# A change to a kernel

A Trainium2 kernel in Tile. Each change is traced through the code before it is run; then its result is given, and at the end why.

## The inputs

From the reference program:

~~~python
kernel_name = 'mk_adj_preln_d4_adj_128_f2ca2a'
~~~

The reference program's inputs, by name, type and shape:

~~~text
x: float32 [64, 256, 128]
adj: float32 [64, 256, 256]
L0_gnn_W: float32 [128, 128]
L0_gnn_b: float32 [128]
L1_gnn_att_w: float32 [256]
L1_gnn_att_b: float32 []
L2_gnn_W1: float32 [256, 128]
L2_gnn_b1: float32 [128]
L2_gnn_g1: float32 [128]
L2_gnn_be1: float32 [128]
L2_gnn_W2: float32 [256, 128]
L2_gnn_b2: float32 [128]
L2_gnn_g2: float32 [128]
L2_gnn_be2: float32 [128]
L3_gnn_ws0: float32 [128, 128]
L3_gnn_bs0: float32 [128]
L3_gnn_wd0: float32 [128, 128]
L3_gnn_bd0: float32 [128]
L3_gnn_wn0: float32 [128, 128]
L3_gnn_bn0: float32 [128]
L3_gnn_wu0: float32 [384, 128]
L3_gnn_bu0: float32 [128]
L3_gnn_ws1: float32 [128, 128]
L3_gnn_bs1: float32 [128]
L3_gnn_wd1: float32 [128, 128]
L3_gnn_bd1: float32 [128]
L3_gnn_wn1: float32 [128, 128]
L3_gnn_bn1: float32 [128]
L3_gnn_wu1: float32 [384, 128]
L3_gnn_bu1: float32 [128]
L3_gnn_ws2: float32 [256, 128]
L3_gnn_bs2: float32 [128]
L3_gnn_wd2: float32 [256, 128]
L3_gnn_bd2: float32 [128]
L3_gnn_wn2: float32 [256, 128]
L3_gnn_bn2: float32 [128]
L3_gnn_wu2: float32 [384, 128]
L3_gnn_bu2: float32 [128]
L3_gnn_ws3: float32 [384, 128]
L3_gnn_bs3: float32 [128]
L3_gnn_wd3: float32 [384, 128]
L3_gnn_bd3: float32 [128]
L3_gnn_wn3: float32 [384, 128]
L3_gnn_bn3: float32 [128]
L3_gnn_wu3: float32 [384, 128]
L3_gnn_bu3: float32 [128]
~~~

## The kernel

This version passes the check below. Parts that the changes do not touch are left out, as marked.

~~~python
from contextlib import ExitStack
import concourse.bass as bass
import concourse.tile as tile
from concourse import mybir
from concourse._compat import with_exitstack
from concourse.masks import make_identity
F32 = mybir.dt.float32
AF = mybir.ActivationFunctionType
ALU = mybir.AluOpType
AX = mybir.AxisListType
BF16 = mybir.dt.bfloat16
FP16 = mybir.dt.float16
P = 128
N = 256
NC = N // P
D = 128
GI = 8
GS = 4
IB, NIB = 32, 8
JB, NJB = 86, 3
NQ = P // IB
NT = NIB * NJB
NF = NC * NJB
CAP = 128
TB = 4
TE = 6
GAPL, GAPM, GAPE, SETL = 0.4, 0.2, 0.15, 1.0
MSGS = 4
LN_EPS = 1e-5
DEG_EPS = 1e-6
MIN_NORM = 1e-15
U_MAX = 1.0 - 2.0**-23
L2_EPS = 1e-12
SIG_MIN, SIG_MAX = -87.0, 43.0
TINY = 1e-12
def in_turn(main, side):
    got, live = [None, None], [main, side]
    while any(live):
        for n in (0, 0, 1):
            if live[n] is not None:
                try:
                    next(live[n])
                except StopIteration as e:
                    got[n], live[n] = e.value, None
    return got
class Graph:
    pass
class Clock:
    WINDOW, FED = 3.4133, 0.36
    AFTER = {"vector": 0.034, "scalar": 0.034, "gpsimd": 0.07, "tensor": 0.055, "sync": 0.06}
    SETS = {AF.Exp: "natural_log_exp_and_others", AF.Ln: "natural_log_exp_and_others"}
    SETS |= {AF.Gelu: "gelu_and_others", AF.Tanh: "gelu_and_others"}
    def __init__(self, tc):
        self.tc, self.nc = tc, tc.nc
        self.free, self.written, self.read = {}, {}, {}
        self.now = self.end = 0.0
        self.set = self.first = self.kind = None
        self.window, self.fed, self.full = self.WINDOW, 0.0, True
    def __getattr__(self, name):
        return Engine(self, name, getattr(self.nc, name))
    def since(self, time):
        self.end = self.now = max(self.end, time)
    def cost(self, engine, name, begin, out, args, kw):
        def columns(x):
            n = 1
            for k in x.shape[1:]:
                n *= k
            return n
# ... lines 69 to 116 left out
                self.fed, self.window = 0.0, self.window + self.WINDOW
            self.fed += fed * n * rows * wide / P**2
            return (busy, ends) if self.full else (2 * busy, 1.6 * ends)
        return 0.45, self.LANDING
    def could(self, time, engine, functions):
        other = functions and functions != self.set
        return max(time, self.free.get(engine, 0.0)) + (SETL if other else 0.0)
    LANDING = 2.5
    fill = None
    def keep_warm(self, begin):
        lhsT, rhs, out = self.fill
        gap = begin - self.free.get("tensor", 0.0)
        n = int((gap - GAPM) / GAPE) if gap > GAPL and begin > 100 else 0
        if self.read.get(out.name, (0.0, None))[0] > self.free.get("tensor", 0.0):
            n = 0
        for _ in range(n):
            self.tc.keep_in_program_order(
                self.nc.tensor.matmul(out, lhsT=lhsT, rhs=rhs, start=False, stop=False, skip_group_check=True)
            )
            self.fed += rhs.shape[1]
    def took(self, engine, name, args, kw):
        out = kw.get("out", args[0] if args else None)
        outs = [x for x in (out, kw.get("accum_out")) if x is not None]
        tiles = [x for x in (*args, *kw.values()) if hasattr(x, "shape") and hasattr(x, "name")]
        begin = max(self.now, self.free.get(engine, 0.0))
        after = self.AFTER[engine]
        for x in tiles:
            end, by = self.written.get(x.name, (0.0, None))
            if by != engine or engine in ("vector", "scalar") and x not in outs:
                begin = max(begin, end + after)
        for x in outs:
            end, by = self.read.get(x.name, (0.0, None))
            if by != engine:
                begin = max(begin, end + after)
        if engine == "tensor" and self.fill:
            self.keep_warm(begin)
        busy, ends = self.cost(engine, name, begin, out, args, kw)
        self.free[engine] = begin + busy
        for x in tiles:
            self.read[x.name] = begin + ends, engine
        for x in outs:
            self.written[x.name] = begin + ends, engine
        return begin + ends
class Engine:
    def __init__(self, clock, name, engine):
        self.clock, self.name, self.engine = clock, name, engine
    def __getattr__(self, op):
        f = getattr(self.engine, op)
        def issue(*args, **kw):
            c = self.clock
            func = kw.get("func", args[2] if self.name == "scalar" and len(args) > 2 else None)
            c.first = c.first or (self.name, c.SETS.get(func))
            c.end = max(c.end, c.took(self.name, op, args, kw))
            return c.tc.keep_in_program_order(f(*args, **kw))
        return issue
class Sparse:
    def __init__(self, ctx, tc, w, most):
        self.tc, self.nc, self.w, self.most = tc, tc.nc, w, most
        self.const = ctx.enter_context(tc.tile_pool(name="const", bufs=1))
        self.nc = self.clock = Clock(tc)
        self.sb = ctx.enter_context(tc.tile_pool(name="sb", bufs=2))
        psum = bass.MemoryType.PSUM
        self.free = {"ps": 7, "psa": 1}
        for name, bufs in self.free.items():
            setattr(self, name, ctx.enter_context(tc.tile_pool(name=name, bufs=bufs, space=psum)))
        self.free |= {"msg": MSGS, "pre": 3}
        self.closed = dict.fromkeys(self.free, 0.0)
    def t(self, name, shape, bufs=None, dtype=F32):
        return self.sb.tile(shape, dtype, tag=name, name=name, bufs=bufs)
    def bank(self, pool, shape=(P, NC, N)):
        yield from self.take(pool.name)
        return pool.tile(list(shape), F32, tag="bank", name="bank")
    def take(self, name):
        while self.free[name] == 0:
            self.clock.since(self.closed[name])
            yield
        self.free[name] -= 1
    def close(self, pool):
        self.give(pool.name)
    def give(self, name):
        self.free[name] += 1
        self.closed[name] = self.clock.end
    def c(self, name, shape, dtype=F32):
        return self.const.tile(shape, dtype, tag=name, name=name)
    def column(self, name, src, out=None):
        if out is None:
            out = self.c(name, [P, 1])
        self.nc.sync.dma_start(out=out, in_=src.rearrange("(p o) -> p o", o=1))
        return out
    def row(self, name, src, out=None):
        if out is None:
            out = self.c(name, [P, src.shape[0]])
        self.nc.sync.dma_start(out=out, in_=src.rearrange("(o f) -> o f", o=1).broadcast_to([P, src.shape[0]]))
        return out
    def matrix(self, name, src, pool=None):
        k = src.shape[0] // P
        out = (pool or self.const).tile([P, k, src.shape[1]], F32, tag=name, name=name)
        self.nc.sync.dma_start(out=out, in_=src.rearrange("(k p) n -> p k n", p=P))
        return out
    def full(self, name, shape, value):
        out = self.c(name, shape)
        self.nc.vector.memset(out, value)
        return out
    def mm(self, out, pairs):
        for n, (lhsT, rhs) in enumerate(pairs):
            self.nc.tensor.matmul(out, lhsT=lhsT, rhs=rhs, start=n == 0, stop=n == len(pairs) - 1)
    def pow(self, out, base, exponent):
        self.nc.gpsimd.tensor_tensor(out, base, exponent, ALU.pow)
    def rsqrt(self, out, base, least, op=ALU.add):
        self.nc.gpsimd.tensor_scalar(out, base, least, None, op)
        self.pow(out, out, self.mhalf[:, : out.shape[1]])
    def dot(self, out, a, b):
        junk = self.t("junk", [P, D], bufs=1)
        self.nc.vector.tensor_tensor_reduce(
            out=junk, in0=a, in1=b, scale=1.0, scalar=0.0, op0=ALU.mult, op1=ALU.add, accum_out=out
        )
    @staticmethod
    def over(row, n):
        return row.rearrange("p (o d) -> p o d", o=1).to_broadcast([P, n, row.shape[1]])
    @staticmethod
    def along(col, n):
        return col.rearrange("p (k o) -> p k o", o=1).to_broadcast([P, col.shape[1], n])
    @staticmethod
    def width(j):
        return min(JB, N - j * JB)
    def ready(self, n, part):
        return self.left[part] >= n and all(self.left[other] > n - k for other, k in self.behind[part])
    def at(self, n, part):
        times = [self.when.get((other, n - k), 0.0) for other, k in [(part, 1)] + self.behind[part]]
        return max(times)
    def leave(self, n, part):
        self.left[part] = n + 1
        self.when[part, n] = self.clock.end
    def together(self, n, pieces):
        ends = []
        def piece(one):
            yield from one
            ends.append(self.clock.end)
        self.live += [[self.clock.end, n, "", piece(one), None] for one in pieces]
        while len(ends) < len(pieces):
            yield
        self.clock.since(max(ends))
    def enter(self, n, old, new):
        while not self.ready(n, new):
            yield
        self.leave(n, old)
        self.clock.since(self.at(n, new))
        yield
    def setup(self):
# ... lines 266 to 297 left out
        self.pagg = self.psa.tile([P, 2, NC, D], F32, tag="pagg", name="pagg")
        nc.vector.memset(self.pagg, 0.0)
        self.clock.fill = self.identb, self.off[:, 0], self.pagg[:, 1].rearrange("p c d -> p (c d)")
    def products(self):
# ... lines 302 to 304 left out
        pt = self.ps.tile([P, 2, D], F32, tag="bank", name="bank")
# ... lines 306 to 309 left out
        pb = self.ps.tile([P, 4], F32, tag="bank", name="bank")
# ... lines 311 to 321 left out
        pq = self.ps.tile([P, D], F32, tag="bank", name="bank")
# ... lines 323 to 329 left out
        self.w1g = self.c("w1g", [P, 2, D])
        nc.vector.tensor_tensor(self.w1g, w1, self.over(g1, 2), ALU.mult)
    def fold(self):
        nc, w = self.nc, self.w
# ... lines 334 to 336 left out
        def matrix(at, src):
            k = src.shape[0] // P
            out = room[:, at : at + src.shape[0]].rearrange("p (k n) -> p k n", k=k)
            nc.sync.dma_start(out=out, in_=src.rearrange("(k p) n -> p k n", p=P))
            return out
        for n in range(4):
# ... lines 343 to 353 left out
            yield
            for m, (s, part) in enumerate((("s", 0), ("d", 2), ("n", 1))):
                turn += 1
                raw = matrix((6 + turn % 2 * 3) * P, w[f"L3_gnn_w{s}{n}"])
# ... lines 358 to 399 left out
    def setup_lanes(self):
# ... lines 401 to 405 left out
        for c in range(NC):
            cols = slice(c * P, (c + 1) * P)
            nc.vector.tensor_tensor(off[:, c, cols], off[:, c, cols], identb, ALU.subtract)
        self.off = off
        self.anew = self.c("anew", [P, NF * JB], BF16)
# ... lines 411 to 417 left out
        for q in range(1, NQ):
            cols = slice(q * IB, (q + 1) * IB)
            nc.gpsimd.affine_select(
                out=incl[:, cols],
                in_=incl[:, cols],
                pattern=[[0, IB]],
                compare_op=ALU.is_ge,
# ... lines 425 to 436 left out
        nc.vector.memset(lane1[P - IB :], 1.0)
        self.lane1 = self.over(lane1, NJB)
        self.pos = []
        for n in range(2):
            pos = self.c(f"pos{n}", [P, NF, P], BF16)
            nc.vector.memset(pos, 0.0)
            for f in range(NF):
                for q in range(NQ):
                    rows = slice(q * IB, (q + 1) * IB)
                    nc.vector.tensor_copy(pos[rows, f, P - IB :], identb[rows, rows])
            self.pos.append(pos)
        self.entries = self.c("entries", [P, NJB, NIB, 2 * IB + 1])
        nc.gpsimd.memset(self.entries, 0.0)
        self.tiny = self.full("tiny", [P, 1], TINY)
        self.table = self.c("table", [P, NIB, NJB, D])
        self.folded = False
    def norm_scale(self, x, name):
        nc = self.nc
        st = self.t("lnst" + name, [P, NC, 6])
        mv = self.t("lnmv" + name, [P, NC, 2])
        for c in range(NC):
            nc.vector.bn_stats(st[:, c, :], x[:, c, :])
            yield
        for c in range(NC):
            nc.vector.bn_aggr(mv[:, c, :], st[:, c, :])
            yield
        rs = self.t("lnrs" + name, [P, NC])
        yield
        self.rsqrt(rs, mv[:, :, 1], LN_EPS)
        yield
        return mv[:, :, 0], rs
    def pre_norm(self, x, name, extra=0, bufs=(1, 1)):
        nc = self.nc
        h = self.t("h" + name, [P, NC, D + extra], bufs=bufs[0])
        if extra:
            nc.gpsimd.memset(h[:, :, D : D + 1], 1.0)
            yield
        mean, rs = yield from self.norm_scale(x, name)
        nb = self.t("lnnb" + name, [P, NC])
        nc.vector.scalar_tensor_tensor(nb, mean, -1.0, rs, ALU.mult, ALU.mult)
        yield
        for c in range(NC):
            nc.scalar.activation(h[:, c, :D], x[:, c, :], AF.Relu, bias=nb[:, c : c + 1], scale=rs[:, c : c + 1])
            yield
        yield
        pt = yield from self.bank(self.ps, (P, N))
        for c in range(NC):
            nc.tensor.transpose(pt[:, c * P : (c + 1) * P], h[:, c, :D], self.ident)
        yield
        hT = self.t("hT" + name, [P, N], bufs=bufs[1])
        nc.scalar.copy(hT, pt)
        yield
        self.close(self.ps)
        yield
        return h, hT
    def adjacency(self, n, g):
        nc = self.nc
        adj = g.adj
        g.nrm = self.t("nrm", [P, NC])
        nc.vector.tensor_reduce(g.nrm, adj, AX.X, ALU.add, apply_absolute_value=True)
        yield
        self.rsqrt(g.nrm, g.nrm, DEG_EPS)
        yield
        pt = yield from self.bank(self.ps)
        for c in range(NC):
            for k in range(NC):
                nc.tensor.transpose(pt[:, k, c * P : (c + 1) * P], adj[:, c, k * P : (k + 1) * P], self.ident)
        yield
        g.adjT = self.t("adjT", [P, NC, N], bufs=3)
        nc.scalar.copy(g.adjT, pt)
        yield
        self.close(self.ps)
        yield
        g.diag = self.t("diag", [P, NC], bufs=8)
        for c in range(NC):
            self.dot(g.diag[:, c : c + 1], adj[:, c, c * P : (c + 1) * P], self.ident)
            yield
        inv = g.inv = self.t("inv", [P, 2 * NC], bufs=6)
        for a, of in enumerate((adj, g.adjT)):
            for c in range(NC):
                junk = self.t("junka", [P, N], bufs=1)
                k = a * NC + c
                nc.scalar.activation(junk, of[:, c, :], AF.Square, accum_out=inv[:, k : k + 1])
                yield
        self.rsqrt(inv, inv, L2_EPS**2, ALU.max)
        yield
    def scaled(self, n, g):
        nc = self.nc
        pb = yield from self.bank(self.ps)
        for a in range(2):
            for c in range(NC):
                k = a * NC + c
                nc.tensor.transpose(pb[:, a, c * P : (c + 1) * P], g.inv[:, k : k + 1].to_broadcast([P, P]), self.ident)
        yield
        binv = self.t("binv", [P, 2, N], bufs=1)
        nc.scalar.copy(binv, pb)
        yield
        self.close(self.ps)
        yield
        g.adjn = self.t("adjn", [P, NC, N])
        nc.gpsimd.tensor_tensor(g.adjn, g.adjT, self.over(binv[:, 0, :], NC), ALU.mult)
        yield
        g.adjc = self.t("adjc", [P, NC, N])
        nc.gpsimd.tensor_tensor(g.adjc, g.adj, self.over(binv[:, 1, :], NC), ALU.mult)
        yield
    def lanes(self, n, g):
        nc = self.nc
        mask = self.t("mask", [P, NC, NJB * JB], dtype=BF16)
        nc.gpsimd.memset(mask[:, :, N:], 0.0)
        yield
        nc.vector.scalar_tensor_tensor(mask[:, :, :N], g.adj, 0.0, self.off, ALU.not_equal, ALU.mult)
        yield
        rank = self.t("rank", [P, NF, JB], dtype=BF16)
        nc.vector.tensor_tensor_scan(
            rank.rearrange("p f j -> p (f j)"), self.anew, mask.rearrange("p c j -> p (c j)"), 0.0, ALU.mult, ALU.add
        )
        yield
        po = yield from self.bank(self.ps, (P, 2, NF))
        self.mm(po[:, 0, :], [(self.excl, rank[:, :, JB - 1])])
        self.mm(po[:, 1, :], [(self.incl, rank[:, :, JB - 1])])
        yield
        at = self.t("at", [P, 2, NF])
        nc.vector.tensor_copy(at, po)
        yield
        lim = self.t("lim", [P, 2, NF])
        nc.vector.tensor_scalar_add(lim[:, 0, :], po[:, 0, :], -0.25)
        yield
        nc.vector.tensor_scalar_add(lim[:, 1, :], po[:, 1, :], -0.75)
        yield
        self.close(self.ps)
        nc.vector.tensor_tensor(self.most, self.most, at[:, 1, :], ALU.max)
        yield
        yield from self.enter(n, "lanes", "places")
        pos = self.pos[n % 2]
        maskb = mask.rearrange("p c (b j) -> p (c b) j", j=JB)
        for f in range(NF):
            nc.vector.scalar_tensor_tensor(
                pos[:, f, :JB], rank[:, f, :], at[:, 0, f : f + 1], maskb[:, f, :], ALU.add, ALU.mult
            )
            yield
            if f % 2:
                yield
        held = self.t("held", [P, NF, CAP], bufs=1, dtype=FP16)
        own = self.t("own", [P, NF, CAP], dtype=BF16)
        for f in range(NF):
            nc.vector.tensor_scalar(
                held[:, f, :], self.lane, lim[:, 0, f : f + 1], lim[:, 1, f : f + 1], ALU.max, ALU.min
            )
            yield
            if f % 2:
                yield
        nc.vector.tensor_tensor(own, held, self.over(self.lane, NF), ALU.is_equal)
        yield
        yield from self.enter(n, "places", "hot")
        g.hot = self.t("hot", [P, NT, CAP], bufs=3)
        g.tgt = self.t("tgt", [P, NT, IB + 1], bufs=3, dtype=BF16)
        nc.gpsimd.memset(g.tgt[:, :, IB:], 1.0)
        yield
        def block_row(i):
            c, q = divmod(i, NQ)
            rows = slice(q * IB, (q + 1) * IB)
            pr = yield from self.bank(self.ps, (P, NJB, CAP))
            for j in range(NJB):
                f = c * NJB + j
                self.mm(pr[:, j, :], [(pos[rows, f, :], own[rows, f, :])])
            yield
            nc.vector.tensor_tensor(g.hot[:, i * NJB : (i + 1) * NJB, :], pr, self.lane1, ALU.is_equal)
            yield
            self.close(self.ps)
            yield
        def targets(q):
            rows = slice(q * IB, (q + 1) * IB)
            pr = yield from self.bank(self.ps, (P, NC, NJB, IB))
            for c in range(NC):
                for j in range(NJB):
                    f = c * NJB + j
                    self.mm(pr[:, c, j, :], [(own[rows, f, :], pos[rows, f, P - IB :])])
            yield
            nc.scalar.copy(g.tgt.rearrange("p (c q j) t -> p c q j t", c=NC, q=NQ)[:, :, q, :, :IB], pr)
            yield
            self.close(self.ps)
            yield
        yield from self.together(n, [block_row(i) for i in range(NIB)] + [targets(q) for q in range(NQ)])
    def layer0(self, n, g):
        nc = self.nc
        x = g.x
# ... lines 623 to 633 left out
        for c in range(NC):
            self.mm(pout[:, c, :], [(g.adjT[:, k, c * P : (c + 1) * P], sup[:, k, :]) for k in range(NC)])
        yield
        y = self.t("hT0", [P, N], bufs=1).rearrange("p (c d) -> p c d", c=NC)
# ... lines 638 to 686 left out
    def layer1(self, n, g):
# ... lines 688 to 713 left out
        pr = yield from self.bank(self.ps)
        for k, col in enumerate((bm, neg[:, :, 1])):
            for c in range(NC):
                nc.tensor.transpose(pr[:, k, c * P : (c + 1) * P], col[:, c : c + 1].to_broadcast([P, P]), self.ident)
# ... lines 718 to 722 left out
        yield
        yield from self.enter(n, "layer1", "ball")
        bi, ni = rows[:, 0, :], rows[:, 1, :]
        lg = self.t("lg", [P, 2, NC, N], bufs=1)
# ... lines 727 to 729 left out
        def gate():
            for c in range(NC):
                nc.vector.tensor_scalar(z[:, c, :], ni, neg[:, c, 0:1], SIG_MAX, ALU.add, ALU.min)
                yield
            nc.scalar.activation(z, z, AF.Exp)
            yield
            nc.scalar.activation(z, z, AF.Ln, bias=1.0)
            yield
        def distances():
# ... lines 739 to 742 left out
            d, den = lg[:, 0], lg[:, 1]
            nc.vector.scalar_tensor_tensor(d, pg, -2.0, self.over(bi, NC), ALU.mult, ALU.subtract)
            yield
            self.close(self.ps)
# ... lines 747 to 776 left out
        yield
        nc.gpsimd.tensor_tensor(s, s, g.adjT, ALU.mult)
        yield
        nc.vector.scalar_tensor_tensor(w, z, 0.5, s, ALU.mult, ALU.mult)
# ... lines 781 to 784 left out
        yield
        yield from self.enter(n, "ball", "map")
        m = self.t("m", [P, NC])
        nc.gpsimd.tensor_scalar(m, bm, MIN_NORM, None, ALU.max)
# ... lines 789 to 872 left out
        yield
    def messages(self, pre, m, rs):
        nc = self.nc
        for a in range(len(rs)):
            nc.vector.scalar_tensor_tensor(m[:, a, :], pre[:, a, :], rs[a], self.be1, ALU.mult, ALU.add)
            yield
        if pre is not m:
            self.close(self.ps)
            self.give("pre")
        yield
        nc.scalar.activation(m[:, : len(rs)], m[:, : len(rs)], AF.Gelu)
        yield
    def squares(self, out, of):
        junk = self.t("junka", [P, N], bufs=1)[:, :D]
        self.nc.scalar.activation(junk[: of.shape[0]], of, AF.Square, accum_out=out)
    def layer2(self, n, g):
        nc = self.nc
# ... lines 890 to 897 left out
        def turned():
            pt = yield from self.bank(self.ps, (P, N))
            self.mm(pt, [(self.q, hT)])
            yield
            nc.scalar.activation(t2, pt, AF.Identity, bias=self.qb)
            yield
            self.close(self.ps)
            yield
        def near_squares():
            pa = yield from self.bank(self.ps, (P, NJB, D))
            for j in range(NJB):
                w = self.width(j)
                self.mm(pa[:w, j, :], [(hT[:, j * JB : j * JB + w], self.w1[:, 0, :])])
            yield
            for j in range(NJB):
                w = self.width(j)
                self.squares(a2[:w, j : j + 1], pa[:w, j, :])
                yield
            self.close(self.ps)
            yield
        def far_squares():
            pc = yield from self.bank(self.ps, (P, NC, D + 1))
            for c in range(NC):
                self.mm(pc[:, c, :], [(hT[:, c * P : (c + 1) * P], self.w1c)])
            yield
            for c in range(NC):
                self.squares(c2[:, c : c + 1], pc[:, c, :D])
                yield
            nc.vector.scalar_tensor_tensor(c2, pc[:, :, D], self.b1sq, c2, ALU.add, ALU.add)
            yield
            self.close(self.ps)
            yield
        def diagonal():
            po = yield from self.bank(self.ps, (P, NC, D))
            for c in range(NC):
                self.mm(po[:, c, :], [(hT[:, c * P : (c + 1) * P], self.w1own)])
            yield
            nc.vector.tensor_tensor(own, po, self.over(self.b1, NC), ALU.add)
            yield
            self.close(self.ps)
            yield
            for c in range(NC):
                self.squares(var[:, NT + c : NT + c + 1], own[:, c, :])
                yield
        def sources():
# ... lines 943 to 948 left out
            w = self.width(NJB - 1)
            b1 = self.over(self.b1g, NJB)
            nc.vector.tensor_tensor(a[:JB, : NJB - 1], pa[:JB, : NJB - 1], b1[:JB, : NJB - 1], ALU.add)
            yield
# ... lines 953 to 982 left out
        yield from self.together(n, [turned(), near_squares(), far_squares()])
        yield from self.enter(n, "layer2", "pairs")
        def adjacent(js):
            pt = yield from self.bank(self.ps)
            for k, j in enumerate(js):
                w = self.width(j)
                for c in range(NC):
                    nc.tensor.transpose(pt[:w, k, c * P : (c + 1) * P], g.adj[:, c, j * JB : j * JB + w], self.ident)
            yield
            for k, j in enumerate(js):
                w = self.width(j)
                nc.scalar.copy(entries[:w, j, :, :IB], pt[:w, k, :].rearrange("p (i t) -> p i t", t=IB))
# ... lines 995 to 997 left out
        def sums(js):
            pg = yield from self.bank(self.ps)
            for k, j in enumerate(js):
                w = self.width(j)
                self.mm(pg[:w, k, :], [(hT[:, j * JB : j * JB + w], t2)])
            yield
            for k, j in enumerate(js):
                w = self.width(j)
                nc.scalar.activation(
# ... lines 1007 to 1014 left out
        def far():
            for q in range(NQ):
                of = c2[q * IB : (q + 1) * IB].rearrange("p (o c) -> p o c", o=1).to_broadcast([IB, NJB, NC])
                nc.scalar.copy(entries[P - IB :, :, q::NQ, 2 * IB], of)
                yield
        yield from self.together(n, [f(js) for f in (adjacent, sums) for js in ((0, 1), (2,))] + [far()])
# ... lines 1021 to 1036 left out
        yield from self.together(n, [entries_of(t0) for t0 in range(0, NT, TE)] + [sources(), targets(), diagonal()])
# ... lines 1038 to 1043 left out
        yield
        yield from self.enter(n, "pairs", "messages")
        g.sums = 0
        pagg = self.pagg[:, 0]
        def own_messages():
            for c in range(NC):
                nc.vector.scalar_tensor_tensor(
                    own[:, c, :], own[:, c, :], rs[:, NT + c : NT + c + 1], self.g1, ALU.mult, ALU.mult
                )
                yield
            nc.vector.tensor_tensor(own, own, self.over(self.be1, NC), ALU.add)
            yield
            nc.scalar.activation(own, own, AF.Gelu)
            yield
        def block_sums(c, j):
            ts = [(c * NQ + q) * NJB + j for q in range(NQ)]
            yield from self.take("pre")
            pre = yield from self.bank(self.ps, (P, TB, CAP))
            for q, t in enumerate(ts):
                self.mm(pre[:, q, :], [(g.hot[:, t, :], table[:, c * NQ + q, j, :])])
            yield
            yield from self.take("msg")
            m = self.t("msg", [P, TB, D], bufs=MSGS)
            yield from self.messages(pre, m, [rs[:, t : t + 1] for t in ts])
            g.sums += 1
            for q, t in enumerate(ts):
                nc.tensor.matmul(
                    pagg[q * IB : (q + 1) * IB, c, :],
# ... lines 1072 to 1074 left out
                    stop=g.sums == NC * NJB,
                    skip_group_check=True,
                )
            self.give("msg")
            yield
        yield from self.together(n, [block_sums(c, j) for c in range(NC) for j in range(NJB)] + [own_messages()])
        while not self.ready(n, "update"):
            yield
        agg = self.t("agg", [P, NC, D], bufs=1)
        for c in range(NC):
            nc.vector.scalar_tensor_tensor(
                agg[:, c, :], own[:, c, :], g.diag[:, c : c + 1], pagg[:, c, :], ALU.mult, ALU.add
            )
            yield
        yield from self.enter(n, "messages", "update")
        pt = yield from self.bank(self.ps, (P, N))
        for c in range(NC):
            nc.tensor.transpose(pt[:, c * P : (c + 1) * P], agg[:, c, :], self.ident)
        yield
        aggT = self.t("aggT", [P, N], bufs=1)
        nc.scalar.copy(aggT, pt)
        yield
        self.close(self.ps)
        yield
        pu = yield from self.bank(self.ps, (P, NC, D))
        for c in range(NC):
            cols = slice(c * P, (c + 1) * P)
            self.mm(pu[:, c, :], [(hT[:, cols], self.w2[:, 0, :]), (aggT[:, cols], self.w2[:, 1, :])])
        yield
        y = self.t("agg", [P, NC, D], bufs=1)
        nc.vector.tensor_tensor(y, pu, self.over(self.b2, NC), ALU.add)
        yield
        self.close(self.ps)
        mean, rs = yield from self.norm_scale(y, "2o")
        g.x3 = self.t("x3", [P, NC, D])
        for c in range(NC):
            nc.vector.scalar_tensor_tensor(y[:, c, :], y[:, c, :], mean[:, c : c + 1], self.g2, ALU.subtract, ALU.mult)
            yield
            nc.vector.scalar_tensor_tensor(y[:, c, :], y[:, c, :], rs[:, c : c + 1], self.be2, ALU.mult, ALU.add)
            yield
        nc.vector.tensor_tensor(g.x3, y, x, ALU.add)
        yield
    def layer3(self, n, g):
        nc = self.nc
        x = g.x3
        _, hT = yield from self.pre_norm(x, "3", bufs=(1, 2))
        f = [hT]
        for k in range(4):
            if k == 2:
                yield from self.enter(n, "layer3", "end")
            ins = {0: [0], 1: [1], 2: [2, 1], 3: [3, 1, 0]}[k]
            psd = yield from self.bank(self.ps)
            for c in range(NC):
                cols = slice(c * P, (c + 1) * P)
                self.mm(psd[:, c, :], [(f[s][:, cols], self.wsd[k][:, m, :]) for m, s in enumerate(ins)])
            yield
            sd = self.t("sd", [P, NC, 2 * D])
            nc.vector.tensor_tensor(sd, psd, self.over(self.bsd[k], NC), ALU.add)
            yield
            self.close(self.ps)
            yield
            if k < 3:
                po = yield from self.bank(self.ps, (P, N))
                pairs = [(self.wn[k][:, m, :], f[s]) for m, s in enumerate(ins)]
                for c in range(NC):
                    pairs += [(sd[:, c, :D], g.adjn[:, c, :]), (sd[:, c, D:], g.adjc[:, c, :])]
                self.mm(po, pairs)
                yield
                f.append(self.t(f"f{k + 1}", [P, N], bufs=2 if k < 2 else 1))
                nc.scalar.activation(f[-1], po, AF.Tanh, bias=self.bu[k])
                yield
                self.close(self.ps)
                yield
            else:
                po = yield from self.bank(self.ps, (P, NC, D))
                for c in range(NC):
                    cols = slice(c * P, (c + 1) * P)
                    pairs = [(f[s][:, cols], self.wn[k][:, m, :]) for m, s in enumerate(ins)]
                    for e in range(NC):
                        pairs += [(g.adjn[:, e, cols], sd[:, e, :D]), (g.adjc[:, e, cols], sd[:, e, D:])]
                    self.mm(po[:, c, :], pairs)
                yield
                xo = self.t("xo", [P, NC, D], bufs=1)
                nc.vector.tensor_tensor(xo, po, self.over(self.bu[k], NC), ALU.add)
                yield
                self.close(self.ps)
                yield
        nc.scalar.activation(xo, xo, AF.Tanh)
        yield
        nc.vector.tensor_tensor(xo, xo, x, ALU.add)
        yield
        nc.sync.dma_start(out=g.out.rearrange("(c p) d -> p c d", p=P), in_=xo)
        yield
    def load(self, n, g, x, adj, out):
        nc = self.nc
        g.x, g.adj, g.out = self.t("x", [P, NC, D]), self.t("adj", [P, NC, N], bufs=6), out[n]
        nc.sync.dma_start(out=g.adj, in_=adj[n].rearrange("(c p) n -> p c n", p=P))
        nc.sync.dma_start(out=g.x, in_=x[n].rearrange("(c p) d -> p c d", p=P))
        yield
    def run(self, x, adj, out, B):
        def point(one):
            at = []
            while hasattr(one, "gi_frame") and one.gi_frame:
                at.append((one.gi_code.co_name, one.gi_frame.f_lineno))
                one = one.gi_yieldfrom
            return tuple(at)
        first = {}
        layers = {
            "load": (lambda n, g: self.load(n, g, x, adj, out), "load"),
            "adjacency": (self.adjacency, "adjacency"),
            "scaled": (self.scaled, "scaled"),
            "layer0": (self.layer0, "layer0"),
            "lanes": (self.lanes, "hot"),
            "layer1": (self.layer1, "map"),
            "layer2": (self.layer2, "update"),
            "layer3": (self.layer3, "end"),
        }
        self.behind = {
            "load": [("pairs", 6), ("scaled", 6), ("layer0", 2)],
            "adjacency": [("load", 0), ("layer0", 2), ("scaled", 3), ("ball", 3)],
            "scaled": [("adjacency", 0), ("end", 2)],
            "layer0": [("adjacency", 0), ("map", 3)],
            "lanes": [("load", 0), ("places", 2)],
            "places": [("hot", 2)],
            "hot": [("messages", 3), ("pairs", 3)],
            "layer1": [("layer0", 0), ("ball", 2), ("map", 3)],
            "ball": [("map", 2)],
            "map": [("update", 3)],
            "layer2": [("map", 0), ("update", 2)],
            "pairs": [("hot", 0), ("messages", 2)],
            "messages": [],
            "update": [("end", 2)],
            "layer3": [("update", 0), ("scaled", 0)],
            "end": [],
        }
        graphs = [Graph() for _ in range(B)]
        clock = self.clock
        loaded = self.load(0, graphs[0], x, adj, out)
        next(loaded)
        self.setup()
        self.left = dict.fromkeys(self.behind, 0)
        self.when = {}
        begun = dict.fromkeys(layers, 0)
        live = self.live = [[clock.end, -1, "", self.fold(), None]]
        live.append([clock.end, 0, "load", loaded, "load"])
        begun["load"] = 1
        while self.left["end"] < B:
            for name, (layer, last) in layers.items():
                n = begun[name]
                if n < B and self.ready(n, name):
                    live.append([self.at(n, name), n, name, layer(n, graphs[n]), last])
                    begun[name] += 1
            points = [point(one[3]) for one in live]
            begin = [clock.could(one[0], *first.get(p, (None, None))) for one, p in zip(live, points)]
            soon = min(begin) + 0.05
            k = min((k for k in range(len(live)) if begin[k] <= soon), key=lambda k: (live[k][1], begin[k]))
            one = live[k]
            clock.now = clock.end = one[0]
            clock.first = None
            over = next(one[3], live) is live
            if clock.first:
                first[points[k]] = clock.first
            one[0] = max(clock.end, one[0] + 0.02)
            if over:
                clock.end = one[0]
                live.remove(one)
                if one[4]:
                    self.leave(one[1], one[4])
class Dense:
    def __init__(self, ctx, tc, w):
        self.tc, self.nc, self.w = tc, tc.nc, w
        self.const = ctx.enter_context(tc.tile_pool(name="const", bufs=1))
        self.sb = ctx.enter_context(tc.tile_pool(name="sb", bufs=2))
        self.pair = ctx.enter_context(tc.tile_pool(name="pair", bufs=1))
        self.big = ctx.enter_context(tc.tile_pool(name="big", bufs=2))
        self.ps = ctx.enter_context(tc.tile_pool(name="ps", bufs=4, space=bass.MemoryType.PSUM))
        self.psr = ctx.enter_context(tc.tile_pool(name="psr", bufs=2, space=bass.MemoryType.PSUM))
        self.setup()
    def t(self, name, shape, pool=None, bufs=None):
        return (pool or self.sb).tile(shape, F32, tag=name, name=name, bufs=bufs)
    def kept(self, name, shape):
        return self.t(name, shape, bufs=1)
    def bank(self):
        return self.ps.tile([P, NC, N], F32, tag="bank", name="bank")
    def c(self, name, shape):
        return self.const.tile(shape, F32, tag=name, name=name)
    def column(self, name, src):
        out = self.c(name, [P, 1])
        self.nc.sync.dma_start(out=out, in_=src.rearrange("(p o) -> p o", o=1))
        return out
    def row(self, name, src, out=None):
        if out is None:
            out = self.c(name, [P, src.shape[0]])
        self.nc.sync.dma_start(out=out, in_=src.rearrange("(o f) -> o f", o=1).broadcast_to([P, src.shape[0]]))
        return out
    def matrix(self, name, src):
        k = src.shape[0] // P
        out = self.c(name, [P, k, src.shape[1]])
        self.nc.sync.dma_start(out=out, in_=src.rearrange("(k p) n -> p k n", p=P))
        return out
    def full(self, name, shape, value):
        out = self.c(name, shape)
        self.nc.vector.memset(out, value)
        return out
    def setup(self):
# ... lines 1280 to 1308 left out
        for n in range(4):
            k = w[f"L3_gnn_ws{n}"].shape[0] // P
            wsd = self.c(f"wsd{n}", [P, k, 2 * D])
            bsd = self.c(f"bsd{n}", [P, 2 * D])
            for m, s in enumerate("sd"):
                nc.sync.dma_start(
                    out=wsd[:, :, m * D : (m + 1) * D],
# ... lines 1316 to 1324 left out
            self.bu.append(vector(f"bu{n}", w[f"L3_gnn_bu{n}"]))
    def mm(self, out, pairs):
        for n, (lhsT, rhs) in enumerate(pairs):
            self.nc.tensor.matmul(out, lhsT=lhsT, rhs=rhs, start=n == 0, stop=n == len(pairs) - 1)
    def pow(self, out, base, exponent):
        self.nc.gpsimd.tensor_tensor(out, base, exponent, ALU.pow)
    def rsqrt(self, out, x, tmp):
        nc = self.nc
        nc.scalar.activation(out, x, AF.Sqrt)
        yield
        nc.vector.reciprocal(out, out)
        yield
        nc.gpsimd.tensor_tensor(tmp, x, out, ALU.mult)
        yield
        nc.vector.scalar_tensor_tensor(tmp, tmp, -0.5, out, ALU.mult, ALU.mult)
        nc.vector.scalar_tensor_tensor(out, tmp, 1.5, out, ALU.add, ALU.mult)
# ... lines 1341 to 1363 left out
    def pre_norm(self, x, ones=False):
# ... lines 1365 to 1368 left out
        yield from self.normalize(h, x, relu=True)
# ... lines 1370 to 1376 left out
        return h, hT
    def spread(self, out, cols):
        for c, col in enumerate(cols):
            self.mm(out[:, c * P : (c + 1) * P], [(col.to_broadcast([P, P]), self.ident)])
    def layer0(self, x, adj, adjT):
        nc = self.nc
        _, hT = yield from self.pre_norm(x)
        deg = self.t("deg", [P, NC])
        nc.vector.tensor_reduce(deg, adj, AX.X, ALU.add, apply_absolute_value=True)
# ... lines 1386 to 1397 left out
        for c in range(NC):
            self.mm(
                pout[:, c, :D],
                [(adjT[:, k, c * P : (c + 1) * P], sup[:, k, :]) for k in range(NC)],
            )
            nc.vector.scalar_tensor_tensor(y[:, c, :], pout[:, c, :D], nrm[:, c : c + 1], self.b0, ALU.mult, ALU.add)
# ... lines 1404 to 1412 left out
    def layer1(self, x, adjT):
        nc = self.nc
        F = NC * N
# ... lines 1416 to 1493 left out
        wt = self.t("wt", [P, NC, N], self.pair)
        nc.vector.scalar_tensor_tensor(wt, dist, 0.0, adjT, ALU.is_gt, ALU.mult)
        nc.gpsimd.tensor_tensor(wt, wt, sg, ALU.mult)
        nc.vector.tensor_tensor(rden.rearrange("p c n -> p (c n)"), ath[:, :F], rden.rearrange("p c n -> p (c n)"), ALU.mult)
# ... lines 1498 to 1503 left out
        for c in range(NC):
            cols = slice(c * P, (c + 1) * P)
            self.mm(psup[:, c, : D + 1], [(wt[:, k, cols], h[:, k, :]) for k in range(NC)])
            self.mm(psup[:, c, D + 1 : D + 2], [(dist[:, k, cols], self.ones[:, 0:1]) for k in range(NC)])
        yield
        m = self.t("m", [P, NC])
# ... lines 1510 to 1555 left out
    def dot(self, out, a, b, junk):
        self.nc.vector.tensor_tensor_reduce(
            out=junk, in0=a, in1=b, scale=1.0, scalar=0.0, op0=ALU.mult, op1=ALU.add, accum_out=out
        )
    def layer2_front(self, x):
# ... lines 1561 to 1579 left out
        for c in range(NC):
            cols = slice(c * P, (c + 1) * P)
            self.mm(pv[:, c, :], [(ct[:, cols], a), (self.ones[:, :P], a2), (c2[:, cols], self.ones)])
            yield
        var = self.t("var", [P, NC, N])
# ... lines 1585 to 1593 left out
    def layer2_messages(self, adj_rows, front):
# ... lines 1595 to 1598 left out
        def summed(i0, z, ab):
            for g in range(GI):
                self.dot(agg[:, i0 + g : i0 + g + 1], z[:, g, :], ab[:, g, :], junk)
                if g % 2:
                    yield
        before = None
        for i0 in range(0, N, GI):
# ... lines 1606 to 1608 left out
            for g0 in range(0, GI, GS):
                pr = self.psr.tile([P, GS, N], F32, tag="pr", name="pr")
# ... lines 1611 to 1622 left out
    def layer2_tail(self, front, agg):
# ... lines 1624 to 1627 left out
        for c in range(NC):
            cols = slice(c * P, (c + 1) * P)
            self.mm(pu[:, c, :D], [(hT[:, cols], self.w2[:, 0, :]), (agg[:, cols], self.w2[:, 1, :])])
            nc.vector.tensor_tensor(y[:, c, :], pu[:, c, :D], self.b2, ALU.add)
        yield
# ... lines 1633 to 1642 left out
    def inverse_norms(self, rows, name):
# ... lines 1644 to 1659 left out
        return out
    def layer3(self, x, adj, adjT, rinv, cinv):
        nc = self.nc
        _, hT = yield from self.pre_norm(x)
        f = [hT]
        xo = self.t("xo", [P, NC, D])
        for n in range(4):
            ins = {0: [0], 1: [1], 2: [2, 1], 3: [3, 1, 0]}[n]
            psd = self.bank()
            sd = self.t("sd", [P, NC, 2 * D])
            for c in range(NC):
                cols = slice(c * P, (c + 1) * P)
                self.mm(psd[:, c, :], [(f[s][:, cols], self.wsd[n][:, k, :]) for k, s in enumerate(ins)])
                nc.vector.tensor_tensor(sd[:, c, :], psd[:, c, :], self.bsd[n], ALU.add)
                yield
            pself = self.bank()
            self.mm(pself[:, 0, :], [(self.wn[n][:, k, :], f[s]) for k, s in enumerate(ins)])
            upd = self.t("upd", [P, 3, N])
            nc.vector.tensor_scalar(upd[:, 1, :], pself[:, 0, :], self.bn[n][:, 0:1], None, ALU.add)
            pagg = self.bank()
            self.mm(pagg[:, 0, :], [(sd[:, k, :D], adjT[:, k, :]) for k in range(NC)])
            self.mm(pagg[:, 1, :], [(sd[:, k, D:], adj[:, k, :]) for k in range(NC)])
            yield
            nc.vector.tensor_tensor(upd[:, 0, :], pagg[:, 0, :], rinv, ALU.mult)
# ... lines 1684 to 1692 left out
            else:
                for c in range(NC):
                    cols = slice(c * P, (c + 1) * P)
                    self.mm(po[:, c, :D], [(upd[:, k, cols], self.wu[n][:, k, :]) for k in range(3)])
                    nc.vector.tensor_tensor(xo[:, c, :], po[:, c, :D], self.bu[n], ALU.add)
                    yield
# ... lines 1699 to 1701 left out
        return xo
    def load(self, b, x, adj, x_dram, adj_dram):
        self.nc.sync.dma_start(out=x, in_=x_dram[b].rearrange("(c p) d -> p c d", p=P))
        self.nc.sync.dma_start(out=adj, in_=adj_dram[b].rearrange("(c p) n -> p c n", p=P))
    def front(self, x, adj):
# ... lines 1707 to 1711 left out
        yield
        adjT = self.kept("adjT", [P, NC, N])
        nc.scalar.copy(adjT, pt)
        yield
        rinv = yield from self.inverse_norms(adj, "rinv")
        cinv = yield from self.inverse_norms(adjT, "cinv")
        x = yield from self.layer0(x, adj, adjT)
        x = yield from self.layer1(x, adjT)
        f = yield from self.layer2_front(x)
        return f, (adj, adjT, rinv, cinv)
    def messages(self, b, adj_dram, front):
        def adj_rows(i0):
            return adj_dram[b, i0 : i0 + GI, :].rearrange("(o g) n -> o g n", o=1).broadcast_to([P, GI, N])
        return self.layer2_messages(adj_rows, front[0])
    def tail(self, b, out, front, agg):
        x = yield from self.layer2_tail(front[0], agg)
        x = yield from self.layer3(x, *front[1])
        self.nc.sync.dma_start(out=out[b].rearrange("(c p) d -> p c d", p=P), in_=x)
@with_exitstack
def net_kernel(ctx: ExitStack, tc: tile.TileContext, ins, out: bass.AP):
    x, adj = ins["x"], ins["adj"]
    B = x.shape[0]
    nc = tc.nc
    kept = ctx.enter_context(tc.tile_pool(name="kept", bufs=1))
    most = kept.tile([P, NF], F32, tag="most", name="most")
# ... lines 1737 to 1739 left out
    one = kept.tile([P, 2], F32, tag="one", name="one")
    nc.vector.tensor_reduce(one[:, 0:1], most, AX.X, ALU.max)
    nc.gpsimd.partition_all_reduce(one[:, 1:2], one[:, 0:1], P, bass.bass_isa.ReduceOp.max)
    over = kept.tile([P, 1], mybir.dt.int32, tag="over", name="over")
    nc.vector.tensor_scalar(over, one[:, 1:2], float(CAP), None, ALU.is_gt)
    over = nc.values_load(over[0:1, 0:1], min_val=0, max_val=1)
    with tc.If(over > 0):
        with ExitStack() as pools:
            net = Dense(pools, tc, ins)
            with tc.For_i(0, B, 1) as b:
                held = net.kept("x", [P, NC, D]), net.kept("adj", [P, NC, N])
                net.load(b, *held, x, adj)
                _, f = in_turn(None, net.front(*held))
                agg, _ = in_turn(net.messages(b, adj, f[0:]), None)
                in_turn(None, net.tail(b, out, f, agg))
_INS = ["x", "adj", "L0_gnn_W", "L0_gnn_b", "L1_gnn_att_w", "L1_gnn_att_b"]
_INS += [f"L2_gnn_{n}" for n in ("W1", "b1", "g1", "be1", "W2", "b2", "g2", "be2")]
_INS += [f"L3_gnn_{n}{i}" for i in range(4) for n in ("ws", "bs", "wd", "bd", "wn", "bn", "wu", "bu")]
def kernel(**inputs):
# ... lines 1759 to 1763 left out
    for name in _INS:
        a = _np.atleast_1d(_np.ascontiguousarray(inputs[name]))
        arrays[f"in_{name}_dram"] = a
        args[name] = nc.dram_tensor(f"in_{name}_dram", a.shape, mybir.dt.from_np(a.dtype), kind="ExternalInput").ap()
    out = nc.dram_tensor("out_0_dram", inputs["x"].shape, F32, kind="ExternalOutput").ap()
# ... lines 1769 to 1773 left out
~~~

## The check

Each version is built for the chip and then run in the instruction-level simulator with its race detector on. The run must end, and the outputs must be finite and agree with the reference within bounds. A version can fail by a data race, a semaphore race, a deadlock, NaN or inf, wrong values, a read of memory that it has not written, or a refusal by the build. The simulator fills memory that was never written with NaN and refuses most reads of bytes that still belong to an earlier tile. Tile gives a tile its slot at its first write; tiles of one tag take their slots in the order in which the code first writes them, while other ready work may be reordered; a deadlock over slots is found when the kernel is built.

## Change 1, to the kernel above

~~~diff
--- before.py
+++ after.py
@@ -179,7 +179,8 @@
         self.free = {"ps": 7, "psa": 1}
         for name, bufs in self.free.items():
             setattr(self, name, ctx.enter_context(tc.tile_pool(name=name, bufs=bufs, space=psum)))
-        self.free |= {"msg": MSGS, "pre": 3}
+        self.free["ps"]=10
+        self.free |= {"msg": MSGS, "pre": 2}
         self.closed = dict.fromkeys(self.free, 0.0)
     def t(self, name, shape, bufs=None, dtype=F32):
         return self.sb.tile(shape, dtype, tag=name, name=name, bufs=bufs)
~~~

### Trace

1. The diff has one hunk, in `Sparse.__init__`.
   - After the pools are made, `self.free["ps"]=10` raises the count of bank permits. It touches no pool, because `tile_pool(name=name, bufs=bufs, space=psum)` has already run with `bufs` 7 and 1.
   - `"pre": 3` becomes `"pre": 2`, which limits the `block_sums` pieces holding a message bank. `"msg"` stays at `MSGS = 4`.
   - `self.closed` still has the keys ps, psa, msg and pre.

2. Space. Pool `ps` holds 7 slots of tag `bank`. The default `[P, NC, N]` is 2 x 256 x 4 = 2048 bytes, one bank, and `(P, TB, CAP)` is 4 x 128 x 4 = 2048. `pagg` is 2 x 2 x 128 x 4 = 2048 in `psa`. Together that is 8 banks, which the Trainium skill (PSUM) gives as the whole of a partition. The dictionary edit adds no bytes, so there is no space fault.

3. Can `pre` = 2 by itself starve a piece? `block_sums` does `take("pre")`, then `bank`, then `take("msg")`. `messages` ends its reads with `self.close(self.ps)` and `self.give("pre")`. Six pieces compete: two enter, and a third enters after one gives. The holder of `pre` may wait for `msg`, but a holder of `msg` needs no further `pre` or bank before `give("msg")`. With 4 msg permits and 2 pre holders this ends. Closed.

4. What does the `ps` count do? `take` loops on `while self.free[name] == 0`, then subtracts one. With 7 permits, an eighth bank is requested only after some `close`, which stands after the last read of that bank in the code. The first write of a new tile therefore always follows, in emitted order, the last access of some earlier tile. With 10 permits, takes 1 to 7 fill the slots, and takes 8, 9 and 10 also return at once. Three tiles may be written before any of the seven is closed.

5. Does the eighth write corrupt a live bank? A slot is given at first write and only once free, so the write waits for a release. No overwrite or unordered access follows; races and stale reads close here.

6. Can that wait be met? Every operation through `Engine.issue` returns `c.tc.keep_in_program_order(...)`, so later work on an engine does not pass a blocked one. Suppose tiles T1..T7 still have pending readers and the code emits PE writes to T8, then a DVE or ACT reader of T8, then the last readers of T1..T7. T8's matmul waits for a release. T8's reader waits for that matmul. The readers of T1..T7 stand behind it on their engines. That is a cycle.

7. Is it avoided when one old reader precedes T8's reader? Yes. If T1 has its last read on ACT before any ACT instruction depending on PE work after T8, T1 frees and T8 proceeds. Some oversubscriptions are therefore harmless, as are those where a bank is read but `close` sits one `yield` later, as in `adjacency`.

8. Does the emitter reach more than 7 open tiles? `lanes` hands `together` eight `block_row` and four `targets` pieces, twelve in all, each taking a bank. `layer2` runs `turned`, `near_squares` and `far_squares`, then four `adjacent`/`sums` pieces, then four `entries_of` with three others. Other graphs run `adjacency`, `scaled`, `layer1` and `layer3` beside them. Demand exceeds 7 easily, and the loop in `take` was the only throttle.

9. Which reader comes first? `run` picks `key=lambda k: (live[k][1], begin[k])`, so lower graph numbers go ahead of younger ones among the pieces ready soon. Younger graphs can hold banks awaiting reads while an older graph opens the eighth and ninth and reads them first. `messages` reads its bank in four DVE instructions with yields between, and `near_squares` in three ACT ones, which stretches holding times. A message write can also wait for a `pagg` matmul emitted after the blocked PE write, stopping DVE and then the Gelu on ACT. The clock in `took` tracks names and times and knows nothing of slots, so it does not steer away from this.

10. The deciding emission order depends partly on omitted lines (`cost`, `entries_of`, `sources`, parts of `layer1`), so no exact trip is named. A middle `lanes` trip beside an older graph's `layer2` is the likely place.

11. Weighing: values, races and space close. The fault left is the broken invariant that an emitted bank write always has an earlier release. It needs all seven holders behind a dependent reader at least once over many bank uses, which is likely but not certain. The forecast is a slot deadlock found at build; if every oversubscription happens to drain, the version passes.

Verdict before the run: it deadlocks (chance of passing: 27 in 100).

### Result

The version deadlocked.

~~~text
DeadlockException: Deadlock detected!
Tile x_5617 (needed by I-5620, InstDMACopy from kernel.py::170) is waiting for a slot of tag 'x' (without tag= or offset=, a tile's tag is its name) of pool 'sb' (bufs=2); all of that tag's slots are held by x_4367, x_5290.
Tile bank_5510 (needed by I-5511, InstMatmult from kernel.py::170) is waiting for a slot of tag 'bank' (without tag= or offset=, a tile's tag is its name) of pool 'ps' (bufs=7); all of that tag's slots are held by bank_5448, bank_5452, bank_5456, bank_5460, bank_5464, bank_5468, bank_5505.
If the tiles on a line above must be live at the same time, raise bufs= for their tag or give some of them another tag.
  line 1770, in kernel: with tile.TileContext(nc) as tc:
~~~

## Why change 1 failed

Another version passed the same check. Against the failing version (the hunks that bear on the fault; 6 others are left out):

~~~diff
--- before.py
+++ after.py
@@ -179,8 +179,7 @@
         self.free = {"ps": 7, "psa": 1}
         for name, bufs in self.free.items():
             setattr(self, name, ctx.enter_context(tc.tile_pool(name=name, bufs=bufs, space=psum)))
-        self.free["ps"]=10
-        self.free |= {"msg": MSGS, "pre": 2}
+        self.free |= {"msg": MSGS, "pre": 3}
         self.closed = dict.fromkeys(self.free, 0.0)
     def t(self, name, shape, bufs=None, dtype=F32):
         return self.sb.tile(shape, dtype, tag=name, name=name, bufs=bufs)
~~~

`self.free["ps"]=10` lets `take` hand out ten bank permits, while pool `ps` was already built with `bufs=7`. `take` was what kept the emitted order feasible: a `bank` was requested only after `close` had returned one, so an earlier tile's last access already stood ahead of the new first write. With ten permits, up to three further tiles can be written in emitted order before the last reads of the seven holders. `Engine.issue` pins each instruction with `keep_in_program_order`, so those reads can stand behind work that needs the new tile.

The message shows this state: the matmul I-5511 needs bank_5510, and all seven slots are held, by bank_5448 to bank_5505. The instruction that keeps a holder from its release is not named; likely it is a last reader queued behind one that depends on bank_5510 or a later tile. The `x` line, x_5617 waiting for x_4367 and x_5290, is likely a consequence: readers of those tiles sit behind the stalled engines.

Restoring the permits to 7 in hunk 1 cures the cause, since permits equal slots again. The same hunk's return of `"pre"` to 3 only widens a throttle. The original kernel, with 7 and 3, passes.

On a chip. The build stops while the instructions are being ordered, so no program exists and nothing reaches a chip.

The trace in hindsight. Step 4 decided it, with step 6: ten permits over seven slots, and pinned engine order. One step is false: step 8 says the loop in `take` "was the only throttle"; the `ready` gates in `behind` also throttle. Step 9 is right that `messages` reads its bank in four DVE instructions, since `block_sums` passes an `rs` of four entries, and that `near_squares` reads in three. No number there is wrong. The result settles step 11's doubt: at least one oversubscription did not drain. Steps 8 and 10 leaned on left-out lines for the meeting of pieces; the message names no layer, so the `lanes` beside `layer2` guess stays open. The second stalled tag, `x`, was not foreseen.

To carry over. When a generator-scheduled kernel keeps its own permit count beside a tile pool, and pins each engine to program order, check that the permits never exceed the `bufs` of the tag they guard.
